# A change to a kernel

A Trainium2 kernel in Tile. Each change is traced through the code before it is run; then its result is given, and at the end why.

## The inputs

From the reference program:

~~~python
kernel_name = 'mk_gnn_resnorm_d2_gnn_r8_10e588'
~~~

The reference program's inputs, by name, type and shape:

~~~text
x: float32 [2500, 256]
src: int32 [82500]
dst: int32 [82500]
edge_type_8: int32 [82500]
edge_weight1: float32 [82500, 1]
L0_gnn_basis: float32 [2, 8, 256, 256]
L0_gnn_coeff: float32 [2, 8, 8]
L0_gnn_bias: float32 [2, 256]
L1_gnn_W_in: float32 [256, 256]
L1_gnn_b_in: float32 [256]
L1_gnn_W_agg: float32 [3, 256, 256]
L1_gnn_W_self: float32 [3, 256, 256]
L1_gnn_b_hid: float32 [3, 256]
L1_gnn_W_out: float32 [256, 256]
L1_gnn_b_out: float32 [256]
~~~

## The kernel

This version passes the check below.

~~~python
import math
from contextlib import ExitStack
import numpy as np
import concourse.bass as bass
import concourse.tile as tile
from concourse import mybir
from concourse._compat import with_exitstack
F32 = mybir.dt.float32
F16 = mybir.dt.float16
F8 = mybir.dt.float8e4
U8 = mybir.dt.uint8
I32 = mybir.dt.int32
AF = mybir.ActivationFunctionType
OP = mybir.AluOpType
AX = mybir.AxisListType
PSUM = bass.MemoryType.PSUM
DRAM = bass.MemoryType.DRAM
P = 128
N = 2500
E = 82500
D = 256
R = 8
B = 8
EPS = 1e-5
NCH = -(-E // P)
LAST = E - (NCH - 1) * P
NT = -(-N // P)
TRI = [(0, 7), (2, 12), (5, 16)]
QUI = [(0, 7), (2, 12), (5, 16), (9, 20), (12, 25)]
TW, QW = 16, 25
NTRI, NQUI = NCH // 3, NCH // 5
assert NTRI * 3 == NCH and NQUI * 5 == NCH
GT = 8
NG = -(-NTRI // GT)
NPAD = N + 28
DB = 512
NDB = -(-N // DB)
SC = 32.0
SW = 256.0
MARGIN = 4.8
GA = 15
SA = 8
GAP = 24
LAGA = 34
PARTS = [(0, 6), (6, 12), (12, 16), (16, 18)]
BATCH = [(320, 12), (442, 14), (584, 5), (635, 2)]
EARLY_SELF = [(j, o, 448 + 14 * (2 * j + o)) for j in range(3) for o in range(2)] + [(3, 0, 656), (3, 1, 659)]
def rows_of(t):
    return min(P, N - t * P)
def group_tiles():
    mean = E / N
    def dev(e):
        t = e / E
        return MARGIN * math.sqrt((E - N) * t * (1 - t)) + 40
    lo, hi = [], []
    for g in range(NG):
        e0, e1 = g * GT * 3 * P, min((g + 1) * GT * 3 * P, E) - 1
        lo.append(max(0, math.floor((e0 - dev(e0)) / mean) - 1) // P)
        hi.append((min(N, math.ceil((e1 + dev(e1)) / mean) + 2) - 1) // P)
    return lo, hi
TLO, THI = group_tiles()
NB = len(TRI) + len(QUI) + 1
NF = 2 * NT + 2 * NB + 3
def shape_constants():
    g = np.arange(NCH) // (GT * 3)
    crow = np.stack([np.array(TLO)[g] * P, np.array(THI)[g] * P])
    p = np.arange(P)
    ccol = np.concatenate([(p % TW)[:, None], (p[:, None] % 16 == np.arange(16)[None, :])], 1)
    cmax = np.array([b for _, b in TRI] + [b for _, b in QUI] + [P])
    cmin = np.array([a for a, _ in TRI] + [a for a, _ in QUI] + [0])
    return crow.astype(np.float32), ccol.astype(np.float32), np.concatenate([cmin, cmax]).astype(np.float32)
def bcast_rows(ap, n):
    return bass.AP(tensor=ap.tensor, offset=ap.offset, ap=[[0, P], [1, n]])
class Steps:
    def __init__(self):
        self.work = {}
        self.now = -1
    def at(self, step, fn, *args):
        assert step > self.now
        self.work.setdefault(step, []).append((fn, args))
    def run_until(self, step):
        while self.now < step:
            self.now += 1
            for fn, args in self.work.pop(self.now, ()):
                fn(*args)
def layernorm(nc, pool, y, n, eps):
    st = pool.tile([P, nc.vector.BN_STATS_DIM], F32, name="st")
    nc.vector.bn_stats(st[:n], y[:n])
    mv = pool.tile([P, nc.vector.BN_AGGR_DIM], F32, name="mv")
    nc.vector.bn_aggr(mv[:n], st[:n])
    sd = pool.tile([P, 1], F32, name="sd")
    nc.scalar.activation(sd[:n], mv[:n, 1:2], AF.Sqrt, bias=eps[:n])
    nc.vector.reciprocal(sd[:n], sd[:n])
    nc.vector.tensor_scalar(y[:n], y[:n], mv[:n, 0:1], sd[:n], op0=OP.subtract, op1=OP.mult)
def general(ctx, tc, x, srcT, dstT, etT, nrmT, basis, coeff, bias, w_in, b_in, w_agg, w_self, b_hid,
            w_out, b_out, out, x_d, h_d, x1_d):
    nc = tc.nc
    one = ctx.enter_context(tc.tile_pool(name="g_one", bufs=1))
    two = ctx.enter_context(tc.tile_pool(name="g_two", bufs=2))
    ps_s = ctx.enter_context(tc.tile_pool(name="g_ps_s", bufs=1, space=PSUM))
    ps_o = ctx.enter_context(tc.tile_pool(name="g_ps_o", bufs=1, space=PSUM))
    H = NT // 2
    iota = one.tile([P, H * P], F32, name="g_iota")
    nc.gpsimd.iota(iota, pattern=[[1, H * P]], base=0, channel_multiplier=0,
                   allow_small_or_imprecise_dtypes=True)
    iop = one.tile([P, 1], F32, name="g_iop")
    nc.gpsimd.iota(iop, pattern=[[0, 1]], base=0, channel_multiplier=1,
                   allow_small_or_imprecise_dtypes=True)
    ident = one.tile([P, P], F32, name="g_ident")
    nc.vector.tensor_scalar(ident, iota[:, :P], iop, None, op0=OP.is_equal)
    eps = one.tile([P, 1], F32, name="g_eps")
    nc.vector.memset(eps, EPS)
    zero = one.tile([P, 2 * D], F32, name="g_zero")
    nc.vector.memset(zero, 0.0)
    ones = one.tile([P, D], F32, name="g_ones")
    nc.vector.memset(ones, 1.0)
    src = one.tile([P, NCH], I32, name="g_src")
    nc.sync.dma_start(src, srcT)
    rel = one.tile([P, NCH], I32, name="g_rel")
    nc.sync.dma_start(rel, etT)
    dst_i = one.tile([P, NCH], I32, name="g_dsti")
    nc.sync.dma_start(dst_i, dstT)
    nrm = one.tile([P, NCH], F32, name="g_nrm")
    nc.sync.dma_start(nrm, nrmT)
    dst = one.tile([P, NCH], F32, name="g_dst")
    nc.vector.tensor_copy(dst, dst_i)
    srcf = one.tile([P, NCH], F32, name="g_srcf")
    nc.vector.tensor_copy(srcf, src)
    srcr = one.tile([P, NCH], I32, name="g_srcr")
    nc.vector.tensor_scalar(srcr, src, float(R), None, op0=OP.mult)
    nc.vector.tensor_add(rel, srcr, rel)
    W0 = one.tile([P, 2, 2, R, D], F32, name="g_W0")
    cb = one.tile([P, B, 2, R], F32, name="g_cb")
    for b in range(B):
        nc.sync.dma_start(cb[:, b], bcast_rows(coeff[16 * b], 2 * R).rearrange("p (l r) -> p l r", l=2))
    for l in range(2):
        for h in range(2):
            for b in range(B):
                bs = two.tile([P, D], F32, name="g_bs")
                nc.sync.dma_start(bs, basis[l, b, h * P:(h + 1) * P])
                for r in range(R):
                    if b == 0:
                        nc.vector.tensor_scalar(W0[:, l, h, r], bs, cb[:, b, l, r:r + 1], None, op0=OP.mult)
                    else:
                        nc.vector.scalar_tensor_tensor(W0[:, l, h, r], bs, cb[:, b, l, r:r + 1], W0[:, l, h, r],
                                                       op0=OP.mult, op1=OP.add)
    mats = [w_in] + [w[l] for l in range(3) for w in (w_agg, w_self)] + [w_out]
    W1 = one.tile([P, len(mats), 2, D], F32, name="g_W1")
    for k, m in enumerate(mats):
        nc.sync.dma_start(W1[:, k], m.rearrange("(h p) o -> p h o", p=P))
    rows = [bias[0], bias[1], b_in, b_hid[0], b_hid[1], b_hid[2], b_out]
    bb = one.tile([P, len(rows), D], F32, name="g_bb")
    for k, m in enumerate(rows):
        nc.sync.dma_start(bb[:, k], bcast_rows(m, D))
    deg = one.tile([P, NT], F32, name="g_deg")
    def transposed(y, n):
        pt = ps_o.tile([P, 2, P], F32, name="g_pt")
        for f in range(2):
            nc.tensor.transpose(pt[:, f, :n], y[:n, f * P:(f + 1) * P], ident[:n, :n])
        yT = two.tile([P, 2, P], F32, name="g_yT")
        nc.vector.tensor_copy(yT[:, :, :n], pt[:, :, :n])
        return yT
    def segment_sum(table, ix, seg, weights, finish):
        for half in range(2):
            acc = ps_s.tile([P, H // 2, 2 * D], F32, name="g_acc")
            for k in range(H // 2):
                nc.tensor.matmul(acc[:, k], zero[:, :P], zero, start=True, stop=False, skip_group_check=True)
            def chunk(c, n):
                m = two.tile([P, 3], F32, name="g_m")
                nc.vector.tensor_scalar(m[:n, 0:1], seg[:n, c], -float(half * H * P), None, op0=OP.add)
                if weights:
                    nc.vector.tensor_copy(m[:n, 1:2], nrm[:n, c])
                else:
                    nc.vector.memset(m[:n, 1:2], 1.0)
                v = ones
                if table is not None:
                    o = two.tile([P, 1], I32, name="g_o")
                    nc.vector.tensor_copy(o[:n], ix[:n, c])
                    v = two.tile([P, D], F32, name="g_v")
                    nc.gpsimd.indirect_dma_start(
                        out=v[:n], out_offset=None, in_=table,
                        in_offset=bass.IndirectOffsetOnAxis(ap=o[:n, 0:1], axis=0))
                S = two.tile([P, H, P], F32, name="g_S")
                nc.vector.tensor_scalar(S[:n].rearrange("p a b -> p (a b)"), iota[:n], m[:n, 0:1], m[:n, 1:2],
                                        op0=OP.is_equal, op1=OP.mult)
                for k in range(H):
                    nc.tensor.matmul(acc[:, k // 2, (k % 2) * D:(k % 2 + 1) * D], S[:n, k], v[:n],
                                     start=False, stop=False, skip_group_check=True)
            with tc.For_i(0, NCH - 1, 1) as i:
                chunk(bass.ds(i, 1), P)
            chunk(slice(NCH - 1, NCH), LAST)
            for k in range(H):
                finish(half * H + k, acc[:, k // 2, (k % 2) * D:(k % 2 + 1) * D])
    def project(h):
        for t in range(NT):
            n = rows_of(t)
            y = two.tile([P, D], F32, name="g_y")
            nc.sync.dma_start(y[:n], h[t * P:t * P + n])
            yT = transposed(y, n)
            xr = two.tile([P, R, D], F32, name="g_xr")
            for r in range(0, R, 2):
                po = ps_o.tile([P, 2, D], F32, name="g_po")
                for q in range(2):
                    for f in range(2):
                        nc.tensor.matmul(po[:n, q], yT[:, f, :n], W0[:, layer, f, r + q], start=(f == 0), stop=(f == 1))
                nc.scalar.copy(xr[:n, r:r + 2], po[:n])
            nc.sync.dma_start(x_d[t * P:t * P + n], xr[:n])
    def product(ins, n, b):
        po = ps_o.tile([P, D], F32, name="g_pm")
        for k, (yT, m) in enumerate(ins):
            for f in range(2):
                nc.tensor.matmul(po[:n], yT[:, f, :n], W1[:, m, f], start=(k + f == 0),
                                 stop=(k == len(ins) - 1 and f == 1))
        z = two.tile([P, D], F32, name="g_z")
        nc.vector.tensor_add(z[:n], po[:n], bb[:n, b])
        return z
    def end_rel(t, acc):
        n = rows_of(t)
        y = two.tile([P, D], F32, name="g_y")
        nc.vector.tensor_add(y[:n], acc[:n], bb[:n, layer])
        if layer == 0:
            nc.scalar.activation(y[:n], y[:n], AF.Relu)
            nc.sync.dma_start(h_d[0][t * P:t * P + n], y[:n])
            return
        xt = two.tile([P, D], F32, name="g_xt")
        nc.sync.dma_start(xt[:n], x[t * P:t * P + n])
        nc.vector.tensor_add(y[:n], y[:n], xt[:n])
        layernorm(nc, two, y, n, eps)
        nc.sync.dma_start(x1_d[t * P:t * P + n], y[:n])
        z = product([(transposed(y, n), 0)], n, 2)
        nc.sync.dma_start(h_d[1][t * P:t * P + n], z[:n])
    for layer in range(2):
        project(h_d[0] if layer else x)
        segment_sum(x_d.rearrange("n r o -> (n r) o"), rel, dst, True, end_rel)
    def end_degree(t, acc):
        nc.vector.tensor_scalar(deg[:, t:t + 1], acc[:, 0:1], 1.0, None, op0=OP.max)
    segment_sum(None, None, srcf, False, end_degree)
    nc.vector.reciprocal(deg, deg)
    def end_mean(t, acc):
        n = rows_of(t)
        y = two.tile([P, D], F32, name="g_y")
        nc.vector.tensor_scalar(y[:n], acc[:n], deg[:n, t:t + 1], None, op0=OP.mult)
        aT = transposed(y, n)
        xt = two.tile([P, D], F32, name="g_xt")
        nc.sync.dma_start(xt[:n], h_d[(layer + 1) % 2][t * P:t * P + n])
        hT = transposed(xt, n)
        z = product([(aT, 1 + 2 * layer), (hT, 2 + 2 * layer)], n, 3 + layer)
        nc.scalar.activation(z[:n], z[:n], AF.Relu)
        if layer < 2:
            nc.sync.dma_start(h_d[layer % 2][t * P:t * P + n], z[:n])
            return
        q = product([(transposed(z, n), 7)], n, 6)
        xt = two.tile([P, D], F32, name="g_xt")
        nc.sync.dma_start(xt[:n], x1_d[t * P:t * P + n])
        nc.vector.tensor_add(q[:n], q[:n], xt[:n])
        layernorm(nc, two, q, n, eps)
        nc.sync.dma_start(out[t * P:t * P + n], q[:n])
    for layer in range(3):
        segment_sum(h_d[(layer + 1) % 2], dst_i, srcf, False, end_mean)
@with_exitstack
def gnn_kernel(ctx, tc, x, srcT, dstT, etT, nrmT, dst3, dst5, dst5q, dstk, crow, ccol, cbnd,
               basis, coeff, bias, w_in, b_in, w_agg, w_self, b_hid, w_out, b_out, out):
    nc = tc.nc
    ctx.enter_context(tc.manual_schedule())
    dram = ctx.enter_context(tc.tile_pool(name="dram", bufs=1, space=DRAM))
    wr_d = dram.tile([2, 2, R, D, D], F16, name="wr_d")
    h1_d = dram.tile([N, D], F32, name="h1_d")
    x1_d = dram.tile([N, D], F32, name="x1_d")
    h2_d = dram.tile([N, D], F32, name="h2_d")
    xr_d = dram.tile([N, R, D], F32, name="xr_d")
    part_d = dram.tile([NDB, 2, P, DB], F32, name="part_d")
    self_d = dram.tile([NDB, 2, P, DB], F32, name="self_d")
    ideg_d = dram.tile([1, N], F32, name="ideg_d")
    fl = ctx.enter_context(tc.tile_pool(name="fl", bufs=1, side="right"))
    ok = fl.tile([P, NF], F32, name="ok")
    bad = fl.tile([P, 1], I32, name="bad")
    with ExitStack() as fast:
        fast_path(fast, tc, x, srcT, dstT, etT, nrmT, dst3, dst5, dst5q, dstk, crow, ccol, cbnd,
                  basis, coeff, bias, w_in, b_in, w_agg, w_self, b_hid, w_out, b_out, out,
                  wr_d, h1_d, x1_d, part_d, self_d, ideg_d, ok)
    with tc.tile_pool(name="end", bufs=1) as end, tc.tile_pool(name="ps_end", bufs=1, space=PSUM) as ps_end:
        one = end.tile([P, P], F32, name="one")
        nc.vector.memset(one, 1.0)
        s = end.tile([P, 1], F32, name="s")
        nc.vector.reduce_sum(s, ok, axis=AX.X)
        ps = ps_end.tile([P, 1], F32, name="ps")
        nc.tensor.matmul(ps, one, s, start=True, stop=True)
        nc.vector.tensor_scalar(bad, ps, float(2 * N + P * (2 * NB + 2) + E), None, op0=OP.not_equal)
    v = nc.values_load(bad[0:1, 0:1], min_val=0, max_val=1)
    with tc.If(v > 0):
        with ExitStack() as gctx:
            general(gctx, tc, x, srcT, dstT, etT, nrmT, basis, coeff, bias, w_in, b_in, w_agg, w_self, b_hid,
                    w_out, b_out, out, xr_d, [h1_d, h2_d], x1_d)
def fast_path(ctx, tc, x, srcT, dstT, etT, nrmT, dst3, dst5, dst5q, dstk, crow, ccol, cbnd,
              basis, coeff, bias, w_in, b_in, w_agg, w_self, b_hid, w_out, b_out, out,
              wr_d, h1_d, x1_d, part_d, self_d, ideg_d, ok):
    nc = tc.nc
    keep = ctx.enter_context(tc.tile_pool(name="keep", bufs=1, side="right"))
    AT = keep.tile([P, NT, NPAD], F8, name="AT")
    ATu = AT.bitcast(U8)
    ATi = AT.bitcast(I32)
    ATz = AT.rearrange("p a b -> p (a b)").bitcast(F32)
    const = ctx.enter_context(tc.tile_pool(name="const", bufs=1))
    l0 = ctx.enter_context(ExitStack())
    edge = l0.enter_context(tc.tile_pool(name="edge", bufs=1))
    idx = edge.tile([P, NCH], I32, name="idx")
    HEAD = 48
    nc.sync.dma_start(idx[:, :HEAD], srcT[:, :HEAD])
    ident = const.tile([P, P], F32, name="ident")
    iota = const.tile([P, P], F32, name="iota")
    nc.gpsimd.iota(iota, pattern=[[1, P]], base=0, channel_multiplier=0,
                   allow_small_or_imprecise_dtypes=True)
    iop = const.tile([P, 1], F32, name="iop")
    nc.gpsimd.iota(iop, pattern=[[0, 1]], base=0, channel_multiplier=1,
                   allow_small_or_imprecise_dtypes=True)
    ccs = const.tile([P, 17], F32, name="ccs")
    eps = const.tile([P, 1], F32, name="eps")
    ones = const.tile([P, P], F16, name="ones")
    id16 = const.tile([P, P], F16, name="id16")
    one_r = const.tile([1, P], F32, name="one_r")
    gpool = l0.enter_context(tc.tile_pool(name="gpool", bufs=GA + 2))
    spool = l0.enter_context(tc.tile_pool(name="spool", bufs=SA + 4))
    apool = l0.enter_context(tc.tile_pool(name="apool", bufs=2))
    rpool = l0.enter_context(tc.tile_pool(name="rpool", bufs=2))
    ps_a = l0.enter_context(tc.tile_pool(name="ps_a", bufs=2, space=PSUM))
    ps_t = l0.enter_context(tc.tile_pool(name="ps_t", bufs=1, space=PSUM))
    ps_acc = l0.enter_context(tc.tile_pool(name="ps_acc", bufs=3, space=PSUM))
    nrm = edge.tile([P, NCH], F32, name="nrm")
    key = edge.tile([P, NCH], F32, name="key")
    bk = edge.tile([P, NG], F32, name="bk")
    bias_r = edge.tile([1, 2, D], F32, name="bias_r")
    W = edge.tile([P, 2, 2, R, D], F16, name="W")
    l01 = ExitStack()
    build = l01.enter_context(tc.tile_pool(name="build", bufs=1))
    bwork = l01.enter_context(tc.tile_pool(name="bwork", bufs=8))
    ps_b = l01.enter_context(tc.tile_pool(name="ps_b", bufs=2, space=PSUM))
    iota16 = build.tile([P, NT * 13], F16, name="iota16")
    nc.gpsimd.iota(iota16, pattern=[[1, NT * 13]], base=0, channel_multiplier=0,
                   allow_small_or_imprecise_dtypes=True)
    sl = build.tile([P, NCH], F32, name="sl")
    keyA = build.tile([P, NCH], F32, name="keyA")
    bq = build.tile([1, NQUI], I32, name="bq")
    bmx = build.tile([P, NB], F32, name="bmx")
    bmn = build.tile([P, NB], F32, name="bmn")
    gathered = {}
    def gather(layer, c, table):
        n = P if c < NCH - 1 else LAST
        g = gpool.tile([P, D], F32, name="g")
        nc.gpsimd.indirect_dma_start(
            out=g[:n], out_offset=None, in_=table,
            in_offset=bass.IndirectOffsetOnAxis(ap=idx[:n, c:c + 1], axis=0))
        gathered[layer, c] = g
    for c in range(GA):
        gather(0, c, x)
    steps = Steps()
    prep_ctx = ExitStack()
    prep = prep_ctx.enter_context(tc.tile_pool(name="prep", bufs=1))
    ti = prep.tile([P, NCH], I32, name="ti")
    tj = prep.tile([P, NCH], I32, name="tj")
    tb = prep.tile([P, NCH], I32, name="tb")
    rel3 = prep.tile([P, NCH], F32, name="rel3")
    def keys(c0, c1):
        s = slice(c0, c1)
        nc.sync.dma_start(ti[:, s], dstT[:, s])
        nc.sync.dma_start(tb[:, s], bcast_rows(dst3[c0:c1], c1 - c0))
        nc.sync.dma_start(tj[:, s], etT[:, s])
        nc.sync.dma_start(nrm[:, s], nrmT[:, s])
        if c0:
            nc.sync.dma_start(idx[:, s], srcT[:, s])
    def keys_1(c0, c1):
        s = slice(c0, c1)
        nc.vector.tensor_sub(rel3[:, s], ti[:, s], tb[:, s])
        for j, (a, b) in enumerate(TRI):
            s = slice(c0 + j, c1, 3)
            nc.vector.tensor_scalar(key[:, s], tj[:, s], float(b - a), float(a), op0=OP.mult, op1=OP.subtract)
        s = slice(c0, c1)
        nc.vector.tensor_add(key[:, s], key[:, s], rel3[:, s])
    keys(0, HEAD)
    nc.sync.dma_start(ccs, ccol)
    nc.vector.tensor_scalar(ident, iota, iop, None, op0=OP.is_equal)
    nc.vector.tensor_copy(id16, ident)
    keys_1(0, HEAD)
    nc.vector.memset(eps, EPS)
    nc.vector.memset(ones, 1.0)
    nc.vector.memset(one_r, 1.0)
    nc.vector.memset(ok, 0.0)
    cf = prep.tile([P, 2, R], F32, name="cf")
    nc.scalar.dma_start(cf.rearrange("p l r -> p (l r)"), coeff)
    mix = prep.tile([P, 2, R, 16], F32, name="mix")
    nc.vector.tensor_mul(mix, cf[:, :, :, None].to_broadcast([P, 2, R, 16]),
                         ccs[:, None, None, 1:17].to_broadcast([P, 2, R, 16]))
    def w_load(l, q):
        bs = prep.tile([P, 2, D], F32, name="bs", bufs=4)
        nc.sync.dma_start(bs, basis[l].rearrange("b (i k) o -> (b i) k o", k=16)[:, 2 * q:2 * q + 2])
        return bs
    def w_mix(l, q, bs, pool, name):
        wo = prep.tile([P, 2, 2, D], F16, name="wo", bufs=2)
        pw = pool.tile([P, 2, D], F32, name=name)
        nc.tensor.matmul(pw, mix[:, l].rearrange("p r i -> p (r i)"), bs, start=True, stop=True)
        nc.scalar.mul(wo[:, 0], pw, SW)
        nc.vector.scalar_tensor_tensor(wo[:, 1], pw, SW, wo[:, 0], op0=OP.mult, op1=OP.subtract)
        nc.scalar.dma_start(wr_d[l].rearrange("t r (i k) o -> (r i) t k o", k=16)[:, :, 2 * q:2 * q + 2], wo)
    def load_w(l):
        for t in range(2):
            for h in range(2):
                nc.sync.dma_start(W[:, t, h], wr_d[l, t, :, h * P:(h + 1) * P].rearrange("r p o -> p r o"))
    bss = [w_load(0, q) for q in range(4)]
    keys(HEAD, NCH)
    def w_first(q):
        w_mix(0, q, bss[q], ps_b, "pb")
        if q < 4:
            bss.append(w_load(0, q + 4))
        if q == 7:
            load_w(0)
    for q in range(8):
        steps.at(3 + 2 * q, w_first, q)
    tk = prep.tile([P, NG], I32, name="tk")
    def keys_2():
        keys_1(HEAD, NCH)
    def keys_3():
        nc.sync.dma_start(tk, dstk)
        nc.sync.dma_start(tb, bcast_rows(dst5, NCH))
        nc.sync.dma_start(bq, dst5q)
        nc.sync.dma_start(bias_r, bias[None])
    def keys_4():
        nc.vector.tensor_scalar(tj, idx, 127, None, op0=OP.bitwise_and)
        nc.vector.tensor_copy(sl, tj)
        nc.vector.tensor_scalar(tj, idx, 7, None, op0=OP.logical_shift_right)
        nc.vector.tensor_sub(rel3, ti, tb)
        for j, (a, b) in enumerate(QUI):
            s = slice(j, NCH, 5)
            nc.vector.tensor_scalar(keyA[:, s], tj[:, s], float(b - a), float(a), op0=OP.mult, op1=OP.subtract)
        nc.vector.tensor_add(keyA, keyA, rel3)
        nc.vector.tensor_copy(bk, tk)
        nc.vector.tensor_scalar(bk, bk, ccs[:, 0:1], None, op0=OP.add)
    def check_row(row):
        nc.sync.dma_start(tb if row is dst3 else tb.bitcast(F32), bcast_rows(row, NCH))
    def check(k, m, k_max=None, k_min=None):
        for j in range(m):
            v = rel3[:, j:NCH:m]
            if k_max is not False:
                nc.vector.tensor_reduce(bmx[:, k + j:k + j + 1], v, axis=AX.X, op=OP.max)
            if k_min is not False:
                nc.vector.tensor_reduce(bmn[:, k + j:k + j + 1], v, axis=AX.X, op=OP.min)
    def checks(k):
        if k == 0:
            check(3, 5)
            check_row(dst3)
        elif k == 1:
            nc.vector.tensor_sub(rel3, ti, tb)
            check(0, 3)
            check_row(crow[0])
        elif k == 2:
            nc.vector.tensor_sub(rel3, ti, tb.bitcast(F32))
            check(8, 1, k_max=False)
            check_row(crow[1])
        elif k == 3:
            nc.vector.tensor_sub(rel3, ti, tb.bitcast(F32))
            check(8, 1, k_min=False)
            bnd = prep.tile([P, 2 * NB], F32, name="bnd")
            nc.sync.dma_start(bnd, bcast_rows(cbnd, 2 * NB))
            nc.vector.tensor_tensor(ok[:, 2 * NT:2 * NT + NB], bmn, bnd[:, :NB], op=OP.is_ge)
            nc.vector.tensor_tensor(ok[:, 2 * NT + NB:2 * NT + 2 * NB], bmx, bnd[:, NB:], op=OP.is_lt)
    NZ = NT * NPAD // 4
    ZA = 16
    def zero(k):
        n = NZ // ZA
        nc.scalar.memzero(ATz[:, k * n:(k + 1) * n])
    for k in range(ZA):
        steps.at(1 + 2 * k, zero, k)
    steps.at(4, keys_2)
    steps.at(8, keys_3)
    steps.at(20, keys_4)
    w2 = []
    for q in range(8):
        t = 24 * (q + 7) + 13
        steps.at(t - 6, lambda q=q: w2.append(w_load(1, q)))
        steps.at(t, lambda q=q: w_mix(1, q, w2[q], ps_t, "pt"))
    for k in range(4):
        steps.at(400 + 8 * k, checks, k)
    steps.at(430, prep_ctx.close)
    pbs, ohs_, ohd_ = {}, {}, {}
    def count_hot(c):
        n = P if c < NCH - 1 else LAST
        a, b = QUI[c % 5]
        w = b - a
        ohs_[c] = ohs = bwork.tile([P, P], F16, name="ohs")
        nc.vector.tensor_scalar(ohs[:n], iota16[:n, :P], sl[:n, c:c + 1], None, op0=OP.is_equal)
        ohd_[c] = ohd = bwork.tile([P, NT * 13], F16, name="ohd")
        nc.vector.tensor_scalar(ohd[:n, :NT * w], iota16[:n, :NT * w], keyA[:n, c:c + 1], None, op0=OP.is_equal)
    def count_mm(c):
        n = P if c < NCH - 1 else LAST
        q, j = divmod(c, 5)
        a, b = QUI[j]
        if j == 0:
            pbs[q] = ps_b.tile([P, NT, QW], F32, name="pb")
        nc.tensor.matmul(pbs[q][:, :, a:b], ohs_.pop(c)[:n],
                         ohd_.pop(c)[:n, :NT * (b - a)].rearrange("p (s d) -> p s d", s=NT),
                         start=(j == 0), stop=(j == 4), skip_group_check=True)
    def count_add(q):
        v = nc.vector.value_load(bq[0:1, q:q + 1], min_val=0, max_val=N)
        s = ATu[:, :, bass.ds(v, QW)]
        nc.vector.tensor_add(s, s, pbs.pop(q))
    def count_at(c):
        late = c - (NCH - LAGA - 2)
        return c + LAGA if late < 0 else NCH + 12 + late // 2
    for c in range(NCH):
        steps.at(count_at(c), count_hot, c)
        steps.at(count_at(c) + 3, count_mm, c)
        if c % 5 == 4:
            steps.at(count_at(c) + 5, count_add, c // 5)
    tiles_of, first_group, last_group = [], {}, {}
    for g in range(NG):
        tiles_of.append(range(TLO[g], THI[g] + 1))
        for t in tiles_of[-1]:
            first_group.setdefault(t, g)
            last_group[t] = g
    def l0_layer(layer, s0, table, finalize):
        acc, agg, S_, psA_ = {}, {}, {}, {}
        def hot(c):
            n = P if c < NCH - 1 else LAST
            a, b = TRI[c % 3]
            S_[c] = S = spool.tile([P, R * 11], F32, name="S")
            nc.vector.tensor_scalar(S[:n, :R * (b - a)], iota[:n, :R * (b - a)], key[:n, c:c + 1],
                                    nrm[:n, c:c + 1], op0=OP.is_equal, op1=OP.mult)
        def scatter(c):
            n = P if c < NCH - 1 else LAST
            k, j = divmod(c, 3)
            a, b = TRI[j]
            g, bank, bt = k // GT, k // 2, k % 2
            if k % GT == 0 and j == 0:
                agg[g] = apool.tile([P, 2, 2 * R, P], F16, name="agg")
            if bt == 0 and j == 0:
                psA_[bank] = ps_a.tile([P, 2 * R, 2 * TW], F32, name="psA")
            G, S = gathered.pop((layer, c)), S_.pop(c)
            for h in range(2):
                nc.tensor.matmul(psA_[bank][:, h * R:(h + 1) * R, bt * TW + a:bt * TW + b], G[:n, h * P:(h + 1) * P],
                                 S[:n, :R * (b - a)].rearrange("p (r d) -> p r d", r=R),
                                 start=(bt == 0 and j == 0 and h == 0), stop=(j == 2), skip_group_check=True)
            if j == 2 and (bt == 1 or k == NTRI - 1):
                o = (k % GT - bt) * TW
                hi, lo = [agg[g][:, q, :, o:o + (bt + 1) * TW] for q in range(2)]
                ps = psA_.pop(bank)[:, :, :(bt + 1) * TW]
                steps.at(steps.now + 1, lambda: nc.scalar.mul(hi, ps, SC))
                steps.at(steps.now + 2, lambda: nc.vector.scalar_tensor_tensor(
                    lo, ps, SC, hi, op0=OP.mult, op1=OP.subtract))
        def transform(g, part, m, st):
            if part == 0:
                st["pt"] = ps_t.tile([P, D], F32, name="pt")
            for i in range(part * 4, part * 4 + 4):
                for q, t in ((0, 0), (0, 1), (1, 0)):
                    nc.tensor.matmul(st["pt"][:m], agg[g][:, q, i, :m], W[:, t, i // R, i % R],
                                     start=(i == 0 and q == t), stop=(i == 2 * R - 1 and q == 1))
            if part == 3:
                agg.pop(g)
        def select(g, m, st):
            for t in tiles_of[g]:
                st[t] = sel = rpool.tile([P, P], F32, name="sel", bufs=3)
                nc.vector.tensor_scalar(sel[:m], iota[:m], bk[:m, g:g + 1], -float(P * t),
                                        op0=OP.subtract, op1=OP.is_equal)
        def rows(g, m, st):
            st["rows"] = rpool.tile([P, D], F32, name="rows")
            nc.scalar.mul(st["rows"][:m], st["pt"][:m], 1.0 / (SC * SW))
        def begin(g):
            for t in tiles_of[g]:
                if g == first_group[t]:
                    acc[t] = ps_acc.tile([P, D], F32, name="acc")
                    nc.tensor.matmul(acc[t], one_r, bias_r[:, layer], start=True, stop=False)
        def spread(g, m, st):
            for t in tiles_of[g]:
                nc.tensor.matmul(acc[t], st[t][:m], st["rows"][:m], start=False, stop=(g == last_group[t]))
        for c in range(NCH):
            s = s0 + c
            if c + GA < NCH:
                steps.at(s, gather, layer, c + GA, table)
            if c + SA < NCH:
                steps.at(s, hot, c + SA)
            steps.at(s, scatter, c)
        end = 0
        for g in range(NG):
            m = min(GT, NTRI - g * GT) * TW
            e = s0 + min((g + 1) * GT * 3, NCH) - 1
            if g == 0 and layer == 0:
                e += 8
            st = {}
            for part in range(4):
                steps.at(e + 5 + part, transform, g, part, m, st)
            steps.at(e + 6, select, g, m, st)
            steps.at(e + 8, begin, g)
            steps.at(e + 9, rows, g, m, st)
            steps.at(e + 11, spread, g, m, st)
            for t in tiles_of[g]:
                if g == last_group[t]:
                    end = max(end, finalize(e + 12, t, acc))
        return hot, end
    def finish_1(s, t, acc):
        n = rows_of(t)
        def a():
            h = rpool.tile([P, D], F32, name="rows")
            if t % 2:
                nc.scalar.activation(h[:n], acc.pop(t)[:n], AF.Relu)
            else:
                nc.vector.tensor_scalar(h[:n], acc.pop(t)[:n], 0.0, None, op0=OP.max)
            nc.sync.dma_start(h1_d[t * P:t * P + n], h[:n])
        steps.at(s, a)
        return s
    hot, end1 = l0_layer(0, 0, x, finish_1)
    for c in range(SA):
        hot(c)
    S1 = NCH + GAP
    assert end1 < S1 - 2
    steps.run_until(end1)
    hp = ctx.enter_context(tc.tile_pool(name="hp", bufs=1, side="right"))
    hl = [hp.tile([P, NT, 2, D], F16, name="hl0"), None]
    bh = hp.tile([P, 3, 2], F32, name="bh")
    hT = hp.tile([P, 2, 2, NT * P], F16, name="hT")
    Wm = hp.tile([P, 7, 2, 2, D], F16, name="Wm")
    l02 = ExitStack()
    env = {}
    def open_2():
        l01.close()
        env["one"] = l02.enter_context(tc.tile_pool(name="l02a", bufs=1))
        env["work"] = l02.enter_context(tc.tile_pool(name="work", bufs=2))
        env["ps_m"] = l02.enter_context(tc.tile_pool(name="ps_m", bufs=1, space=PSUM))
        env["ps_p"] = l02.enter_context(tc.tile_pool(name="ps_p", bufs=1, space=PSUM))
        env["Win"] = Win = env["one"].tile([P, 2, D], F32, name="Win")
        nc.sync.dma_start(Win, w_in.rearrange("(h p) o -> p h o", p=P))
        env["bin"] = bin_r = env["one"].tile([1, D], F32, name="bin_r")
        nc.sync.dma_start(bin_r, b_in[None])
        env["bo"] = bo_bc = env["one"].tile([P, D], F32, name="bo_bc")
        nc.sync.dma_start(bo_bc, bcast_rows(b_out, D))
    def layernorm(pool, y, n, okc, low):
        st = pool.tile([P, nc.vector.BN_STATS_DIM], F32, name="st")
        nc.vector.bn_stats(st[:n], y[:n])
        mv = pool.tile([P, nc.vector.BN_AGGR_DIM], F32, name="mv")
        nc.vector.bn_aggr(mv[:n], st[:n])
        sd = pool.tile([P, 1], F32, name="sd")
        nc.vector.tensor_scalar(ok[:n, okc:okc + 1], mv[:n, 1:2], 2.0 ** -10 if low else 1e30, None,
                                op0=OP.is_gt if low else OP.is_lt)
        def root():
            nc.scalar.activation(sd[:n], mv[:n, 1:2], AF.Sqrt, bias=eps[:n])
        def rest():
            nc.vector.reciprocal(sd[:n], sd[:n])
            nc.vector.tensor_scalar(y[:n], y[:n], mv[:n, 0:1], sd[:n], op0=OP.subtract, op1=OP.mult)
        return root, rest
    def finish_2(s, t, acc):
        n = rows_of(t)
        d0 = t * P
        st = {}
        def fetch():
            st["x"] = xt = env["work"].tile([P, D], F32, name="xt")
            nc.sync.dma_start(xt[:n], x[d0:d0 + n])
        def a():
            work = env["work"]
            st["y"] = y = work.tile([P, D], F32, name="y")
            nc.vector.tensor_add(y[:n], acc.pop(t)[:n], st["x"][:n])
            st["ln"] = layernorm(work, y, n, t, True)
        def a2():
            st["ln"][0]()
        def b():
            st["ln"][1]()
        def c():
            st["pT"] = pT = env["ps_m"].tile([P, 2, P], F32, name="pm")
            for f in range(2):
                nc.tensor.transpose(pT[:, f, :n], st["y"][:n, f * P:(f + 1) * P], ident[:n, :n])
        def d():
            st["xT"] = xT = env["work"].tile([P, 2, P], F32, name="xT")
            nc.scalar.copy(xT[:, :, :n], st["pT"][:, :, :n])
        def e():
            st["ph"] = ph = env["ps_m"].tile([P, D], F32, name="pm")
            nc.tensor.matmul(ph[:n], one_r[:, :n], env["bin"], start=True, stop=False)
            for f in range(2):
                nc.tensor.matmul(ph[:n], st["xT"][:, f, :n], env["Win"][:, f], start=False, stop=(f == 1))
        def f():
            nc.scalar.mul(hl[0][:n, t, 0], st["ph"][:n], SC)
        def g():
            nc.vector.scalar_tensor_tensor(hl[0][:n, t, 1], st["ph"][:n], SC, hl[0][:n, t, 0],
                                           op0=OP.mult, op1=OP.subtract)
        def turn():
            st["px"] = px = env["ps_m"].tile([P, 2, 2, P], F16, name="pm")
            for q in range(2):
                for f in range(2):
                    nc.tensor.transpose(px[:, q, f, :n], hl[0][:n, t, q, f * P:(f + 1) * P], id16[:n, :n])
        def turned():
            nc.scalar.copy(hT[:, :, :, d0:d0 + n], st["px"][:, :, :, :n])
        def end():
            nc.vector.tensor_add(st["y"][:n], st["y"][:n], env["bo"][:n])
            nc.sync.dma_start(x1_d[d0:d0 + n], st["y"][:n])
        for (t0, t1), (start, _) in zip(PARTS, BATCH):
            assert not t0 <= t < t1 or s + 12 < S1 + start, (t, s + 12 - S1)
        steps.at(s - 3, fetch)
        for k, fn in zip((0, 2, 3, 6, 7, 8, 10, 11, 12, 13, 14), (a, a2, b, c, d, e, f, g, end, turn, turned)):
            steps.at(s + k, fn)
        for j, _, start in EARLY_SELF:
            assert t // 4 != j or s + 14 < S1 + start, (t, s + 14 - S1)
        return s + 14
    def flip(i, j0):
        js = range(j0, min(j0 + 2, NT))
        ni, nj = rows_of(i), min(2 * P, N - j0 * P)
        px = env["ps_p"].tile([P, 2, 2, P], F32, name="pp")
        for k, j in enumerate(js):
            n = rows_of(j)
            nc.tensor.matmul(px[:n, 0, k, :ni], AT[:ni, i, j * P:j * P + n], id16[:ni, :ni], start=True, stop=True)
            if j != i:
                nc.tensor.matmul(px[:ni, 1, k, :n], AT[:n, j, i * P:i * P + ni], id16[:n, :n], start=True, stop=True)
        steps.at(steps.now + 1, flipped, i, j0, px)
    def flipped(i, j0, px):
        ni, nj = rows_of(i), min(2 * P, N - j0 * P)
        full = nj // P
        if full:
            nc.scalar.copy(AT[:, j0:j0 + full, i * P:i * P + ni], px[:, 0, :full, :ni], saturate=False)
        if nj % P:
            n = nj % P
            nc.scalar.copy(AT[:n, j0 + full, i * P:i * P + ni], px[:n, 0, full, :ni], saturate=False)
        o = P if i == j0 else 0
        if nj > o:
            nc.scalar.copy(AT[:ni, i, j0 * P + o:j0 * P + nj],
                           px[:ni, 1].rearrange("p k n -> p (k n)")[:, o:nj], saturate=False)
    def whole(i, k):
        n = NPAD // 2
        u = ATi[:, i, k * n // 4:(k + 1) * n // 4]
        if i == k == 0:
            env["bits"] = env["one"].tile([P, n // 4], I32, name="bits")
            env["deg"] = env["one"].tile([P, NT, 2], F32, name="deg")
            nc.vector.tensor_copy(env["bits"], u)
        else:
            nc.vector.tensor_tensor(env["bits"], env["bits"], u, op=OP.bitwise_or)
        nc.scalar.activation(AT[:, i, k * n:(k + 1) * n], ATu[:, i, k * n:(k + 1) * n], AF.Copy,
                             accum_out=env["deg"][:, i, k:k + 1], saturate=False)
    def degrees():
        bits, one = env["bits"], env["one"]
        nc.vector.tensor_scalar(bits, bits, 0xF0F0F0F0 - (1 << 32), None, op0=OP.bitwise_and)
        nc.vector.tensor_scalar(bits, bits, 0, None, op0=OP.is_equal)
        mn = one.tile([P, 1], F32, name="mn")
        nc.vector.tensor_reduce(mn, bits, axis=AX.X, op=OP.min)
        nc.vector.tensor_copy(ok[:, NF - 1:], mn)
        dg = one.tile([P, NT], F32, name="dg")
        nc.vector.tensor_add(dg, env["deg"][:, :, 0], env["deg"][:, :, 1])
        nc.vector.reduce_sum(ok[:, NF - 2:NF - 1], dg, axis=AX.X)
        nc.vector.tensor_scalar(dg, dg, 1.0, None, op0=OP.max)
        mx = one.tile([P, 1], F32, name="mx")
        nc.vector.tensor_reduce(mx, dg, axis=AX.X, op=OP.max)
        nc.vector.tensor_scalar(ok[:, NF - 3:NF - 2], mx, 2048.0, None, op0=OP.is_lt)
        nc.vector.reciprocal(dg, dg)
        full = N // P
        with nc.allow_non_contiguous_dma(reason="one number per node"):
            nc.sync.dma_start(ideg_d[0, :full * P].rearrange("(t p) -> p t", p=P), dg[:, :full])
            nc.sync.dma_start(ideg_d[0, full * P:].rearrange("(t p) -> p t", t=1), dg[:N % P, full:])
    def early(b, u):
        j, h = divmod(u, 2)
        d0, w = j * DB, min(DB, N - j * DB)
        t0, t1 = PARTS[b]
        st = {}
        def load():
            st["old"] = env["work"].tile([P, DB], F32, name="old", bufs=5)
            nc.sync.dma_start(st["old"][:, :w], part_d[j, h, :, :w])
        def mm(ts, first, last):
            if first:
                st["p"] = env["ps_p"].tile([P, DB], F32, name="pp")
            for t in ts:
                for q in range(2):
                    nc.tensor.matmul(st["p"][:, :w], hl[0][:, t, q, h * P:(h + 1) * P], AT[:, t, d0:d0 + w],
                                     start=(t == t0 and q == 0), stop=(t == t1 - 1 and q == 1))
        def fin():
            new = st["old"] if b else env["work"].tile([P, DB], F32, name="old", bufs=5)
            if b:
                nc.vector.tensor_add(new[:, :w], st["p"][:, :w], new[:, :w])
            else:
                nc.vector.tensor_copy(new[:, :w], st["p"][:, :w])
            nc.sync.dma_start(part_d[j, h, :, :w], new[:, :w])
        s, gap = BATCH[b]
        s += S1 + u * gap
        half = (t0 + t1) // 2
        if b:
            steps.at(s - 2 if gap > 3 else s - 6, load)
        if gap > 3:
            steps.at(s, mm, range(t0, half), True, False)
            steps.at(s + 1, mm, range(half, t1), False, True)
            steps.at(s + 3, fin)
        else:
            steps.at(s, mm, range(t0, t1), True, True)
            steps.at(s + 1, fin)
    def weigh_part(pw, w, mat, mov, o, first, last):
        k = 0
        for f in range(2):
            for a, b in ((0, 0), (0, 1), (1, 0)):
                nc.tensor.matmul(pw[:, :w], mat[:, a, f, o * P:(o + 1) * P], mov[:, b, f],
                                 start=(first and k == 0), stop=(last and k == 5))
                k += 1
    def early_self(j, o):
        pw = env["ps_p"].tile([P, DB], F32, name="pp")
        weigh_part(pw, DB, Wm[:, 0], hT[:, :, :, j * DB:(j + 1) * DB], o, True, True)
        def out():
            sf = env["work"].tile([P, DB], F32, name="old", bufs=5)
            nc.vector.tensor_copy(sf, pw)
            nc.sync.dma_start(self_d[j, o], sf)
        steps.at(steps.now + 2, out)
    for j, o, start in EARLY_SELF:
        steps.at(S1 + start, early_self, j, o)
    steps.at(count_at(NCH - 1) + 6, open_2)
    def split_w(pool, name, m, dst, bufs=2):
        wt = pool.tile([P, 2 * D], F32, name=name, bufs=bufs).rearrange("p (h o) -> p h o", h=2)
        nc.sync.dma_start(wt, m.rearrange("(h p) o -> p h o", p=P))
        nc.scalar.mul(dst[:, 0], wt, SW)
        nc.vector.scalar_tensor_tensor(dst[:, 1], wt, SW, dst[:, 0], op0=OP.mult, op1=OP.subtract)
    def scale_bias():
        with nc.allow_non_contiguous_dma(reason="bias vectors by partition"):
            nc.sync.dma_start(bh, b_hid.rearrange("l (h p) -> p l h", p=P))
        nc.vector.tensor_scalar(bh, bh, SC, None, op0=OP.mult)
    steps.at(S1 + 42, scale_bias)
    for k, m in enumerate((w_self[0], w_agg[0], w_self[1], w_agg[1], w_self[2], w_agg[2], w_out)):
        steps.at(S1 + 110 + 28 * k, lambda k=k, m=m: split_w(env["work"], "old", m, Wm[:, k], 5))
    s = S1 + 16
    for i in range(NT):
        for k in range(2):
            steps.at(s, whole, i, k)
            s += 2
    steps.at(s, degrees)
    for i in range(NT):
        for j0 in range(i, NT, 2):
            steps.at(s, flip, i, j0)
            s += 2
    assert s <= S1 + BATCH[0][0]
    for b in range(len(PARTS)):
        for u in range(2 * NDB):
            early(b, u)
    load_w(1)
    for c in range(GA):
        gather(1, c, h1_d)
    hot, end2 = l0_layer(1, S1, h1_d, finish_2)
    for c in range(SA):
        hot(c)
    steps.run_until(max(end2, max(steps.work)))
    l02.close()
    l0.close()
    lp = ctx.enter_context(tc.tile_pool(name="lp", bufs=1))
    lw = ctx.enter_context(tc.tile_pool(name="lw", bufs=2))
    ps_g = ctx.enter_context(tc.tile_pool(name="ps_g", bufs=2, space=PSUM))
    ps_w = ctx.enter_context(tc.tile_pool(name="ps_w", bufs=2, space=PSUM))
    ps_x = ctx.enter_context(tc.tile_pool(name="ps_x", bufs=2, space=PSUM))
    hl[1] = lp.tile([P, NT, 2, D], F16, name="hl1")
    def weights(k):
        return Wm[:, k]
    class Block:
        def __init__(self, l, d0, w):
            self.l, self.d0, self.w = l, d0, w
            self.first = PARTS[-1][1] if l == 0 else 0
            self.tiles = range(d0 // P, -(-(d0 + w) // P))
        def fetch(self):
            w, d0 = self.w, self.d0
            self.idg = lw.tile([P, DB], F32, name="idg")
            nc.sync.dma_start(self.idg[:, :w], bcast_rows(ideg_d[0, d0:d0 + w], w))
            self.old = []
            if self.l == 0:
                for h in range(2):
                    old = lw.tile([P, DB], F32, name="tmp", bufs=5)
                    nc.sync.dma_start(old[:, :w], part_d[d0 // DB, h, :, :w])
                    self.old.append(old)
            self.selfs = []
            if self.l == 0 and w == DB:
                for o in range(2):
                    sf = lw.tile([P, DB], F32, name="sf", bufs=4)
                    nc.sync.dma_start(sf, self_d[d0 // DB, o])
                    self.selfs.append(sf)
            self.x1 = {}
        def fetch_x1(self):
            if self.l == 2:
                for t in self.tiles:
                    n = rows_of(t)
                    self.x1[t] = xr = lw.tile([P, DB], F32, name="tmp", bufs=5)[:, :D]
                    nc.sync.dma_start(xr[:n], x1_d[t * P:t * P + n])
        def aggregate(self, ss):
            if ss[0] == self.first:
                self.pg = ps_g.tile([P, 2, DB], F32, name="pg")
            for s in ss:
                k = rows_of(s)
                for h in range(2):
                    for q in range(2):
                        nc.tensor.matmul(self.pg[:, h, :self.w], hl[self.l % 2][:k, s, q, h * P:(h + 1) * P],
                                         AT[:k, s, self.d0:self.d0 + self.w],
                                         start=(s == self.first and q == 0), stop=(s == NT - 1 and q == 1))
        def mean(self):
            w = self.w
            self.agh = lw.tile([P, 2, 2, DB], F16, name="agh")
            ags = []
            for h in range(2):
                ags.append(lw.tile([P, DB], F32, name="ag"))
                ag = ags[h][:, :w]
                if self.old:
                    nc.vector.tensor_add(ag, self.pg[:, h, :w], self.old[h][:, :w])
                    nc.vector.tensor_mul(ag, ag, self.idg[:, :w])
                else:
                    nc.vector.tensor_mul(ag, self.pg[:, h, :w], self.idg[:, :w])
                nc.scalar.copy(self.agh[:, 0, h, :w], ag)
            for h in range(2):
                nc.vector.tensor_sub(self.agh[:, 1, h, :w], ags[h][:, :w], self.agh[:, 0, h, :w])
        def weigh(self, o):
            l, w, s = self.l, self.w, slice(self.d0, self.d0 + self.w)
            pw = ps_w.tile([P, DB], F32, name="pw")
            early = bool(self.selfs)
            if not early:
                weigh_part(pw, w, weights(2 * l), hT[:, :, :, s], o, True, False)
            weigh_part(pw, w, weights(2 * l + 1), self.agh[:, :, :, :w], o, early, True)
            h32 = lw.tile([P, DB], F32, name="h32")
            if early:
                nc.vector.tensor_add(h32, pw, self.selfs[o])
            nc.scalar.activation(h32[:, :w], (h32 if early else pw)[:, :w], AF.Relu, bias=bh[:, l, o:o + 1],
                                 scale=1.0 / SW)
            self.h32 = getattr(self, "h32", []) + [h32]
        def store_h(self):
            w, s = self.w, slice(self.d0, self.d0 + self.w)
            for o in range(2):
                nc.scalar.copy(hT[:, 0, o, s], self.h32[o][:, :w])
                nc.vector.tensor_sub(hT[:, 1, o, s], self.h32[o][:, :w], hT[:, 0, o, s])
        def turn(self, t):
            n = rows_of(t)
            if self.l < 2:
                px = ps_x.tile([P, 2, 2, P], F16, name="px")
                for q in range(2):
                    for f in range(2):
                        nc.tensor.transpose(px[:n, q, f], hT[:, q, f, t * P:t * P + n], id16)
                (nc.scalar.copy if t % 2 or self.l == 0 else nc.vector.tensor_copy)(
                    hl[(self.l + 1) % 2][:n, t], px[:n].rearrange("p q f n -> p q (f n)"))
                return
            px = ps_x.tile([P, D], F32, name="px")
            k = 0
            for f in range(2):
                for a, b in ((0, 0), (1, 0), (0, 1)):
                    nc.tensor.matmul(px[:n], hT[:, a, f, t * P:t * P + n], weights(6)[:, b, f],
                                     start=(k == 0), stop=(k == 5))
                    k += 1
            xr = self.x1[t]
            nc.vector.scalar_tensor_tensor(xr[:n], px[:n], 1.0 / (SC * SW), xr[:n], op0=OP.mult, op1=OP.add)
            for fn in layernorm(lw, xr, n, NT + t, False):
                fn()
            nc.sync.dma_start(out[t * P:t * P + n], xr[:n])
    blocks = [Block(l, d0, min(DB, N - d0)) for l in range(3) for d0 in range(0, N, DB)]
    blocks[-1:] = [Block(2, 2048, 256), Block(2, 2304, 128), Block(2, 2432, N - 2432)]
    blocks[0].fetch()
    def weigh_0(bl):
        bl.fetch_x1()
        bl.weigh(0)
    def weigh_1(bl):
        bl.weigh(1)
        bl.store_h()
    def follow(bl):
        return [lambda: weigh_0(bl), lambda: weigh_1(bl)] + [lambda t=t: bl.turn(t) for t in bl.tiles]
    first = blocks[:NDB]
    for j, bl in enumerate(first):
        blocks[j + 1].fetch()
        bl.aggregate(range(bl.first, NT))
        if j >= 3:
            for t in first[j - 3].tiles:
                first[j - 3].turn(t)
        bl.mean()
        if j >= 1:
            weigh_0(first[j - 1])
            weigh_1(first[j - 1])
    side = follow(first[2])[2:] + follow(first[4])[:2] + follow(first[3])[2:] + follow(first[4])[2:]
    after = {14: [2, 2, 1, 1, 1, 1, 2, 2, 2, 0], 6: [0, 1, 1, 0, 1, 1, 1, 1, 0, 0]}
    for i in range(NDB, len(blocks)):
        bl = blocks[i]
        if i + 1 < len(blocks):
            blocks[i + 1].fetch()
        counts = after.get(len(side), [0] + [1] * 9)
        for k in range(NT // 2):
            bl.aggregate(range(2 * k, 2 * k + 2))
            for _ in range(counts[k]):
                if side:
                    side.pop(0)()
        assert not side
        bl.mean()
        side = follow(bl)
    for fn in side:
        fn()
_INS = ['L0_gnn_basis', 'L0_gnn_coeff', 'L0_gnn_bias', 'L1_gnn_W_in', 'L1_gnn_b_in', 'L1_gnn_W_agg',
        'L1_gnn_W_self', 'L1_gnn_b_hid', 'L1_gnn_W_out', 'L1_gnn_b_out']
def kernel(**inputs):
    import concourse.bacc as _bacc
    import concourse.tile as _tile
    from concourse import mybir as _mybir
    from concourse.bass_utils import run_bass_kernel_spmd as _run
    nc = _bacc.Bacc("TRN2", target_bir_lowering=False, num_devices=1)
    arrays, args = {}, []
    def give(name, a):
        a = np.ascontiguousarray(a)
        arrays[f"in_{name}_dram"] = a
        args.append(nc.dram_tensor(f"in_{name}_dram", a.shape, _mybir.dt.from_np(a.dtype), kind="ExternalInput").ap())
    def columns(name, fill):
        a = np.asarray(inputs[name]).reshape(E)
        if fill:
            a = np.concatenate([a, np.repeat(a[-1:], NCH * P - E)])
        else:
            a = np.pad(a, (0, NCH * P - E))
        return a.reshape(NCH, P)
    give("x", inputs["x"])
    dst = columns("dst", True)
    give("src", columns("src", False).T)
    give("dst", dst.T)
    give("edge_type_8", columns("edge_type_8", False).T)
    give("edge_weight1", columns("edge_weight1", False).T)
    first = dst[:, 0]
    give("dst3", np.repeat(first[::3], 3))
    give("dst5", np.repeat(first[::5], 5))
    give("dst5q", first[::5][None])
    tri = np.concatenate([first[::3], np.repeat(first[-1:], NG * GT - NTRI)])
    give("dstk", np.repeat(tri.reshape(NG, GT), TW, axis=1).T)
    for name, a in zip(("crow", "ccol", "cbnd"), shape_constants()):
        give(name, a)
    for name in _INS:
        a = np.asarray(inputs[name])
        if name == 'L0_gnn_coeff':
            a = np.repeat(a.transpose(2, 0, 1).reshape(B, 2 * R), 16, axis=0)
        give(name, a)
    o = nc.dram_tensor("out_0_dram", (N, D), F32, kind="ExternalOutput").ap()
    with _tile.TileContext(nc) as tc:
        gnn_kernel(tc, *args, o)
    r = _run(nc, [arrays], core_ids=[0])
    return r.results[0]["out_0_dram"]
~~~

## The check

Each version is built for the chip and then run in the instruction-level simulator with its race detector on. The run must end, and the outputs must be finite and agree with the reference within bounds. A version can fail by a data race, a semaphore race, a deadlock, NaN or inf, wrong values, a read of memory that it has not written, or a refusal by the build. The simulator fills memory that was never written with NaN and refuses most reads of bytes that still belong to an earlier tile. Tile gives a tile its slot at its first write; tiles of one tag take their slots in the order in which the code first writes them, while other ready work may be reordered; a deadlock over slots is found when the kernel is built. The race detector takes semaphore waits and drains, with what follows from them, as order. Queue order serves between TensorE's matmuls and transposes, except in the row-tile case below; on another engine it does not order a compute instruction's write after an earlier compute instruction's read, whatever the distance. It also counts as data races, when nothing orders them, two engines on one PSUM bank and 32-partition quadrant, reads included; two matmuls from different row tiles of one tiling mode into one bank and quadrant; and two Pool instructions in which different Q7 cores both read or both write the same 16 partitions, the cores being counted from each operand's start partition. A wait on an engine's compute instruction covers its earlier compute instructions. Most reads of SBUF or PSUM bytes last written under another tensor's name are refused, padding included.

## Change 1, to the kernel above

~~~diff
--- before.py
+++ after.py
@@ -43,8 +43,10 @@
 GAP = 24
 LAGA = 34
 PARTS = [(0, 6), (6, 12), (12, 16), (16, 18)]
-BATCH = [(320, 12), (442, 14), (584, 5), (635, 2)]
-EARLY_SELF = [(j, o, 448 + 14 * (2 * j + o)) for j in range(3) for o in range(2)] + [(3, 0, 656), (3, 1, 659)]
+BATCH = [[320 + 12 * u for u in range(10)], [442 + 14 * u for u in range(10)], [580 + 5 * u for u in range(10)],
+         [636, 638, 640, 642, 653, 656, 657, 658, 663, 668]]
+CLOSE = 634
+EARLY_SELF = [(j, o, 448 + 14 * (2 * j + o)) for j in range(3) for o in range(2)] + [(3, 0, 629), (3, 1, 632)]
 def rows_of(t):
     return min(P, N - t * P)
 def group_tiles():
@@ -686,7 +688,7 @@
         def end():
             nc.vector.tensor_add(st["y"][:n], st["y"][:n], env["bo"][:n])
             nc.sync.dma_start(x1_d[d0:d0 + n], st["y"][:n])
-        for (t0, t1), (start, _) in zip(PARTS, BATCH):
+        for (t0, t1), (start, *_) in zip(PARTS, BATCH):
             assert not t0 <= t < t1 or s + 12 < S1 + start, (t, s + 12 - S1)
         steps.at(s - 3, fetch)
         for k, fn in zip((0, 2, 3, 6, 7, 8, 10, 11, 12, 13, 14), (a, a2, b, c, d, e, f, g, end, turn, turned)):
@@ -756,7 +758,10 @@
             nc.sync.dma_start(st["old"][:, :w], part_d[j, h, :, :w])
         def mm(ts, first, last):
             if first:
-                st["p"] = env["ps_p"].tile([P, DB], F32, name="pp")
+                if steps.now > S1 + NCH + 4:
+                    st["p"] = ps_a.tile([P, 2 * R, 2 * TW], F32, name="psA").rearrange("p a b -> p (a b)")
+                else:
+                    st["p"] = env["ps_p"].tile([P, DB], F32, name="pp")
             for t in ts:
                 for q in range(2):
                     nc.tensor.matmul(st["p"][:, :w], hl[0][:, t, q, h * P:(h + 1) * P], AT[:, t, d0:d0 + w],
@@ -768,12 +773,12 @@
             else:
                 nc.vector.tensor_copy(new[:, :w], st["p"][:, :w])
             nc.sync.dma_start(part_d[j, h, :, :w], new[:, :w])
-        s, gap = BATCH[b]
-        s += S1 + u * gap
+        s = S1 + BATCH[b][u]
+        close = BATCH[b][u] >= CLOSE
         half = (t0 + t1) // 2
         if b:
-            steps.at(s - 2 if gap > 3 else s - 6, load)
-        if gap > 3:
+            steps.at(s - 5 if close else s - 2, load)
+        if not close:
             steps.at(s, mm, range(t0, half), True, False)
             steps.at(s + 1, mm, range(half, t1), False, True)
             steps.at(s + 3, fin)
@@ -791,7 +796,7 @@
         pw = env["ps_p"].tile([P, DB], F32, name="pp")
         weigh_part(pw, DB, Wm[:, 0], hT[:, :, :, j * DB:(j + 1) * DB], o, True, True)
         def out():
-            sf = env["work"].tile([P, DB], F32, name="old", bufs=5)
+            sf = env["work"].tile([P, DB], F32, name="sf", bufs=2)
             nc.vector.tensor_copy(sf, pw)
             nc.sync.dma_start(self_d[j, o], sf)
         steps.at(steps.now + 2, out)
~~~

### Trace

1. The diff, hunk by hunk.
 - Constants: `BATCH` becomes four lists of ten start steps; batch 2 starts at 580 instead of 584, batch 3 gets irregular starts 636..668; `CLOSE = 634` is new; the two `EARLY_SELF` entries for j=3 move from 656/659 to 629/632.
 - `finish_2`: the assert unpacks `(start, *_)`.
 - `mm` in `early`: after step S1+NCH+4 the PSUM tile comes from `ps_a`, tag `psA`, flattened; otherwise from `ps_p`, tag `pp`.
 - Schedule in `early`: `close` replaces `gap > 3`; the `part_d` load goes 5 steps ahead when close, 2 otherwise.
 - `early_self.out`: the SBUF staging tile moves from tag `old` (5 slots) to new tag `sf` (2 slots) in `work`.

2. Base numbers. NCH = 645, NTRI = 215, NG = 27, NT = 20, S1 = 645 + 24 = 669. All steps below are relative to S1. Threshold for `psA` is 649. The unpacking of each list gives its first element, and `assert s <= S1 + BATCH[0][0]` still reads the integer 320, unchanged. `steps.at` demands a future step; the registrations happen when `now` is 656 absolute, and every new step is far beyond it.

3. Do the moved starts trip the asserts, or read `hl[0]` before it is written? Tile 15 covers nodes up to 2047. Group 22 begins at edge 67584; the deviation is about 4.8·109+40 = 562, so TLO is floor(67022/33 − 1)//128 = 15. Group 23 begins at 70656 and gives about 2124//128 = 16. So `last_group[15]` = 22, e = 551, s = 563, and s+12 = 575 < 580 holds. The low half of `hl[0]` is written by `g` at s+11 = 574, before the matmul at 580. Tile 17: group 24 begins at 73728, group 25 at 76800 gives 2314//128 = 18; last group 24, s = 611, 623 < 636. Both close with margin.

4. `EARLY_SELF` for j=3 reads `hT` columns of tiles 12..15. `turned` of tile 15 runs at 563+14 = 577, below 629; the assert `s + 14 < S1 + start` passes. `Wm[:, 0]` is split at 110. The columns are written before the read, under the same name.

5. The single `pp` slot. A second tile whose first write precedes the last read of the first in program order could lock. Batch 1: last unit at 568, fin 571. Batch 2: 580/581 matmul, fin 583; next 585; last 625/626, fin 628. Early self: 629, read 631; 632, read 634. Batch 3 with `pp`: 636 fin 637, 638 fin 639, 640 fin 641, 642 fin 643. Early self entries at 448+14k lie between batch 1 units at 442+14k (fin 445+14k; out 450+14k; next 456). No overlap in the sequence; the slot turns over every time.

6. Which units get `psA`? Starts 653, 656, 657, 658, 663, 668 (u = 4..9); 642 is below 649. The tile is [128, 16, 32] fp32 = 512 columns, 2 KiB, one bank; after the rearrange `[:, :w]` is contiguous with w = 512, or 452 for u = 8, 9. That is one matmul output per bank, as the PSUM rule in the Trainium skill requires. A view taken off a fresh tile before its first write already appears in `split_w`, where the DMA writes through it.

7. Could `psA` collide with the scatter still using it? Bank 106 (k = 212, 213) ends at c = 641; its `nc.scalar.mul` is at 642 and its subtraction at 643. Bank 107 (k = 214 alone, the `k == NTRI - 1` arm) ends at c = 644; reads at 645 and 646. All scatter reads are placed before 649, so the first borrowed tile, at 653, finds a slot whose readers precede it, and Tile orders the new matmul after those readers' release. Later tiles: 653 fin 654; 656 fin 657; 657 fin 658; 658 fin 659; 663 fin 664; 668 fin 669. At 657, `early(3,5)` registered its fin before `early(3,6)` registered its matmul, and two slots exist anyhow. No cycle.

8. Stale data in the borrowed bank? Each unit's first matmul has `start=(t == t0 and q == 0)` with t0 = 16, so the bits of the whole bank are cleared and columns 0..w are overwritten; the remaining three matmuls accumulate. `fin` reads only `:w`, written by this tile. The close path runs `range(16, 18)` in one call with both `first` and `last`. The DVE add has one PSUM input and one SBUF input, within the one-PSUM-input limit. The operands are 128 rows, so no second row tile enters the bank.

9. Are the pools still open at 669? `l0.close()` and `l02.close()` come after `steps.run_until(max(end2, max(steps.work)))`; end2 is 644+12+14 = 670, covering the last fin at 669.

10. Slots of `old` (5). Batch 3 loads: 631, 633, 635, 637, 648, 651, 652, 653, 658, 663; fins: 637, 639, 641, 643, 654, 657, 658, 659, 664, 669. Largest live set is u4..u7 at 653, four tiles. Batch 2's last tile is loaded at 623 and stored at 628. A sixth load therefore always follows the store that frees its slot, also on the SP queue.

11. DRAM order through `part_d`. Batch 2 unit u=9 loads at 623, stores at 628; batch 3 loads the same block at 663. For u=0 the store is at 583 and the load at 631. The DMA page of the Trainium skill says one queue does not order DMAs; here `part_d` is a Tile DRAM tile, so the read carries a semaphore wait on the writing DMA. `Block.fetch` reads after the last fin, by the same tracking; `self_d` for j=3 is now written earlier, still before its reader.

12. Tag `sf`, 2 × 2048 = 4096 bytes more. Sum per partition: `fl` 288, `keep` 20·2528 = 50560, `const` 2208, the `l0` pools 67936 (edge 26336, gpool 17408, spool 4224, apool 16384, rpool 3584), `hp` 55328, `l02a` 5696, `work` 16576 + 4096 = 20672. Total 202688 against about 208 KiB. It fits by about 10 KiB. PSUM stays 2+1+3+1+1 = 8 banks. Reuse of `sf`: the DVE copy for (j, o) must follow the store two uses earlier; uses are 14 steps apart, or 3 for the last pair, and the store is always issued directly after its copy.

13. Weighing. Coverage is unchanged: each of the ten units runs in each batch once, with the same tiles, so the sums are the same. The riskiest new access is the matmul into `psA` at 653 while the bank recently held layer 1's scatter; the reads at 643 and 646, the threshold `S1 + NCH + 4`, and `start` on the first matmul close it. The remaining doubt is the space sum and some unseen builder limit. The forecast is a pass.

Verdict before the run: it passes the check (chance of passing: 91 in 100).

### Result

The version passed the check.

## Why change 1 passed

A near version deadlocked:

~~~text
DeadlockException: Deadlock detected!
Tile pm_21376 (needed by I-21377, InstMatmult from kernel.py::673) is waiting for a slot of tag 'pm' (without tag= or offset=, a tile's tag is its name) of pool 'ps_m' (bufs=1); all of that tag's slots are held by pm_21372.
If the tiles on a line above must be live at the same time, raise bufs= for their tag or give some of them another tag.
  line 1021, in kernel: with _tile.TileContext(nc) as tc:
~~~

From that version to this one:

~~~diff
--- before.py
+++ after.py
@@ -45,5 +45,5 @@
 PARTS = [(0, 6), (6, 12), (12, 16), (16, 18)]
 BATCH = [[320 + 12 * u for u in range(10)], [442 + 14 * u for u in range(10)], [580 + 5 * u for u in range(10)],
-         [636, 638, 640, 642, 653, 656, 657, 658, 663, 665]]
+         [636, 638, 640, 642, 653, 656, 657, 658, 663, 668]]
 CLOSE = 634
 EARLY_SELF = [(j, o, 448 + 14 * (2 * j + o)) for j in range(3) for o in range(2)] + [(3, 0, 629), (3, 1, 632)]
~~~

The place most easily broken is the single `pm` slot when tiles 18 and 19 finish together. Both have group 26 as last group, so `finish_2` is called for both with s = 656 (steps relative to S1).

`e` runs at 664 for both. The matmul of `e` for tile 19 must wait on TensorE until tile 18's `ph` is released. Its last reader is `g`, a `nc.vector` instruction at 667.

In the near version the last unit starts at 665. Its matmuls queue on TensorE behind tile 19's blocked `e`, and `steps.at(s + 1, fin)` puts its `nc.vector.tensor_add` at 666, ahead of `g` on VectorE. So `fin` waits on the matmul, the matmul sits behind `e`, `e` waits on `g`, and `g` sits behind `fin`: a closed cycle.

The message fits: `pm_21372`, then three matmuls, then `pm_21376` and I-21377 match the bias matmul plus two in `e`. The message's line 673 settles the function: the hunk of change 1 that starts at line 688 opens with `def end():`, and counting back from there, line 673 is the bias matmul of `e`.

With 668 the matmul follows `e` and `fin` falls at 669, after `g`. Unit 663 is also safe: for its slot, `c` for tile 19 waits only on ScalarE's `d`. The deciding rule comes from the message and the code's issue order, which `tc.manual_schedule()` fixes on every engine here: under such a fixed order, a slot's release must not sit behind work that needs matmuls or other instructions queued on the waiting engine behind the blocked one.

On a chip. No chip run of this version is shown, and a pass in the simulator leaves that open.

The trace in hindsight. The forecast was right, but no step reached the decisive place. Steps 5, 7, 10 and 12 closed `pp`, `psA`, `old` and `sf`; `pm`, whose single slot tiles 18 and 19 share at 664, was not examined. Step 13 named the matmul at 653 as riskiest, while the near run shows the last start, 668 against 665, to be the tight one.

Step 12 is false in "uses are 14 steps apart, or 3 for the last pair": the starts 518 and 629 are 111 apart. Its total of 202688 bytes recounts correctly.

The result settles the open doubt about the space sum and an unseen builder limit.

To carry over. When moving matmul work between the steps of a schedule with single-slot PSUM tags, check every tag on the same TensorE queue, not only the moved one. Ask whether the moved work's VectorE reader is issued ahead of the VectorE reader that frees a slot TensorE is waiting for.
